# Transformer layer: top-k sparse causal attention, cross-attention and quantised feed-forward

A Trainium2 kernel in Tile, and a series of changes to it. Each change is traced through the code, then its result is given.

The kernel first computes per-token importance weights and head scales, then runs causal self-attention over 16 sequences times 4 index heads, with the projections of the next sequence issued in pieces between those units. For each unit the Vector engine derives a key count from the variance of the gates and sorts the importance values, the Scalar engine takes the sign of every key against the threshold, and TensorE ranks tied keys by position with small BF16 matmuls in PSUM. Keys ranked past the count receive a large negative term in the score accumulation before the softmax. A cross-attention stage and a quantised feed-forward stage follow, the latter spilling its hidden activations to DRAM. Tiles come from tagged pools, and the framework derives the semaphore waits between accesses to them from the recorded reads and writes.

## The inputs

The reference program's inputs, by name, type and shape:

~~~text
x: float32 [16, 256, 512]
ctx_1024: float32 [16, 256, 512]
L0_attn_W_Iq: float32 [512, 128]
L0_attn_W_Ik: float32 [512, 128]
L0_attn_W_Iw: float32 [512, 4]
L0_attn_gate_bias: float32 [4]
L0_attn_head_bias: float32 [16]
L0_attn_W_q: float32 [512, 512]
L0_attn_W_k: float32 [512, 512]
L0_attn_W_v: float32 [512, 512]
L0_attn_W_gv: float32 [512, 512]
L0_attn_W_go: float32 [512, 512]
L0_attn_W_o: float32 [512, 512]
L0_attn_variance_ema: float32 []
L0_xattn_Wq: float32 [512, 512]
L0_xattn_Wkv: float32 [1024, 512]
L0_xattn_Wout: float32 [512, 512]
L0_xattn_lna_g: float32 [512]
L0_xattn_lna_b: float32 [512]
L0_xattn_lnb_g: float32 [32]
L0_xattn_lnb_b: float32 [32]
L0_xattn_Wqh: float32 [32, 32]
L0_xattn_bqh: float32 [32]
L0_xattn_Wkh: float32 [32, 32]
L0_xattn_bkh: float32 [32]
L0_xattn_Wvh: float32 [32, 32]
L0_xattn_bvh: float32 [32]
L0_xattn_theta: float32 []
L0_xattn_threshold: float32 []
L0_xattn_factor: float32 []
L0_xattn_temp: float32 []
L0_ffn_W_in: float32 [512, 2048]
L0_ffn_b_in: float32 [2048]
L0_ffn_W_out: float32 [2048, 512]
L0_ffn_b_out: float32 [512]
~~~

## The kernel

This version passes the check below. Parts that the changes do not touch are left out, as marked.

~~~python
import math
from contextlib import ExitStack
import numpy as np
import concourse.bass as bass
import concourse.tile as tile
from concourse import bass_isa, mybir
from concourse.masks import make_identity
from concourse._compat import with_exitstack
F32 = mybir.dt.float32
BF16 = mybir.dt.bfloat16
I32 = mybir.dt.int32
AF = mybir.ActivationFunctionType
ALU = mybir.AluOpType
AX = mybir.AxisListType
PSUM = bass.MemoryType.PSUM
DRAM = bass.MemoryType.DRAM
P = 128
B, T, C = 16, 256, 512
NTOK = B * T
NT = NTOK // P
H, HD, IH = 16, 32, 4
HPI = H // IH
KC = C // P
W0, W1 = 128, 256
SEG = W0 + W1
SEGS = ((0, W0), (W0, W1))
ES = 16
FF = 2048
NF = FF // P
EPS = 1e-5
K_BASE, K_MIN = 256.0, 32.0
SINK = 4
MAGIC = 12582912.0
TWO23 = 8388608.0
NEG = -1.0e30
LOGIT_MIN = -87.33
FAR = 512.0
RANK0 = 31
TWO40 = 2.0**40
SCALE = 1.0 / math.sqrt(HD)
SHORT = 64
EXP_LOW, EXP_HIGH = -87.8, 88.8
TINY = 2.0**-126
LOW12 = -4096
class Kernel:
    def __init__(self, ctx, tc, ap):
        self.ctx, self.tc, self.nc, self.ap = ctx, tc, tc.nc, ap
        self.n = 0
    def pool(self, name, bufs=1, space=None, stack=None):
        kw = {"space": space} if space is not None else {}
        return (stack or self.ctx).enter_context(self.tc.tile_pool(name=name, bufs=bufs, **kw))
    def t(self, pool, shape, tag, dtype=F32, bufs=None):
        self.n += 1
        return pool.tile(list(shape), dtype, tag=tag, name=f"{tag}_{self.n}", bufs=bufs)
    def constants(self):
        nc, ap = self.nc, self.ap
        cp = self.cp = self.pool("const")
        self.ident = self.t(cp, [P, P], "ident")
        make_identity(nc, self.ident)
        self.ident_bf = self.t(cp, [P, P], "ident_bf", BF16)
        nc.vector.tensor_copy(self.ident_bf, self.ident)
        self.neg_ident = self.t(cp, [P, P], "neg_ident", BF16)
        nc.vector.tensor_scalar_mul(self.neg_ident, self.ident, NEG)
        with ExitStack() as st:
            self.key_constants(cp, self.pool("setup", stack=st))
        self.seen = self.t(cp, [P, 2, HPI], "seen")
        nc.gpsimd.iota(self.seen, pattern=[[P, 2], [0, HPI]], base=1, channel_multiplier=1,
                       allow_small_or_imprecise_dtypes=True)
        self.half_row = self.t(cp, [P, 2, HPI], "half_row")
        for i, (o, w) in enumerate(SEGS):
            nc.gpsimd.memset(self.half_row[:, i, :], w / 2)
        self.half_neg = self.t(cp, [P, IH * HPI], "half_neg")
        nc.gpsimd.memset(self.half_neg, -0.5)
        self.swap = self.t(cp, [P, P], "swap")
        nc.sync.dma_start(self.swap, ap["c_swap"])
    def key_constants(self, cp, tp):
        nc = self.nc
        causal = self.causal = self.t(cp, [P, SEG], "causal")
        nc.gpsimd.memset(causal, 1.0)
        for i, (o, w) in enumerate(SEGS):
            seg = causal[:, o : o + w]
            nc.gpsimd.affine_select(
                out=seg, in_=seg, pattern=[[-1, w]], compare_op=ALU.is_ge,
                fill=0.0, base=P * i, channel_multiplier=1,
            )
        self.shift = self.t(cp, [P, SEG], "shift")
        nc.vector.tensor_scalar_add(self.shift, causal, -1.0)
        for o, _ in SEGS:
            nc.vector.scalar_tensor_tensor(
                self.shift[:, o : o + SINK], causal[:, o : o + SINK], 2.0,
                self.shift[:, o : o + SINK], op0=ALU.mult, op1=ALU.add,
            )
        self.rank = self.t(cp, [P, W1 - RANK0], "rank")
        nc.gpsimd.iota(self.rank, pattern=[[1, W1 - RANK0]], base=RANK0 + 1, channel_multiplier=0,
                       allow_small_or_imprecise_dtypes=True)
        self.far = self.t(cp, [P, P], "far", BF16)
        nc.vector.tensor_scalar_mul(self.far, self.ident, -FAR)
        full = self.t(tp, [P, 2, W1], "tie_f")
        nc.gpsimd.memset(full, -0.5)
        for n in range(2):
            nc.gpsimd.affine_select(
                out=full[:, n, :], in_=full[:, n, :], pattern=[[1, W1]], compare_op=ALU.is_ge,
                fill=0.5, base=-P * n, channel_multiplier=-1,
            )
        self.order = self.t(cp, [P, 2, W1], "order", BF16)
        nc.vector.tensor_copy(self.order, full)
        self.one = self.t(cp, [1, P], "one", BF16)
        nc.vector.memset(self.one, 1.0)
        level = self.t(tp, [1, SEG], "tie_l")
        for o, w in SEGS:
            nc.gpsimd.iota(level[:, o : o + w], pattern=[[1, w]], base=1 - w // 2, channel_multiplier=0,
                           allow_small_or_imprecise_dtypes=True)
        self.level = self.t(cp, [1, SEG], "level", BF16)
        nc.vector.tensor_copy(self.level, level)
    def rows(self, name, n):
        return self.ap[name].rearrange("a n -> (a n)").partition_broadcast(P)
    def two_sum(self, a, b, s, e, t):
        v = self.nc.vector
        v.tensor_add(s, a, b)
        v.tensor_sub(t, s, a)
        v.tensor_sub(e, b, t)
        v.tensor_sub(t, s, t)
        v.tensor_sub(t, a, t)
        v.tensor_add(e, e, t)
    def split(self, x, hi, lo):
        v = self.nc.vector
        v.tensor_scalar(hi.bitcast(I32), x.bitcast(I32), LOW12, None, op0=ALU.bitwise_and)
        v.tensor_sub(lo, x, hi)
    def sigmoid(self, pool, z, out, n):
        v = self.nc.vector
        tl = lambda tag, dt=F32: self.t(pool, [P, n], "sg_" + tag, dt)
        y, k, t, r, p, a, b, c, d = (tl(x) for x in ("y", "k", "t", "r", "p", "a", "b", "c", "d"))
        v.tensor_scalar(y, z, -1.0, EXP_LOW, op0=ALU.mult, op1=ALU.max)
        v.tensor_scalar_min(y, y, EXP_HIGH)
        v.tensor_scalar(t, y, 1.4426950408889634, 0.5, op0=ALU.mult, op1=ALU.add)
# ... lines 136 to 167 left out
    def gates(self):
        nc, ap = self.nc, self.ap
        v, g = nc.vector, nc.gpsimd
        NO = NT * IH
        self.wc = self.t(self.cp, [P, NO + H], "wc")
        self.w = self.wc[:, :NO].rearrange("p (n h) -> p n h", h=IH)
        self.ch = self.wc[:, NO:]
        with ExitStack() as st:
            p1 = self.pool("g1", 1, stack=st)
            self.load_x(p1, [self.sequence(b) for b in range(B)])
            p2 = self.pool("g2", 2, stack=st)
            wb = self.t(p1, [P, C, IH], "wb")
            nc.scalar.dma_start(wb.rearrange("p k h -> p (k h)"),
                                ap["W_Iw"].rearrange("k h -> (k h)").partition_broadcast(P))
# ... lines 182 to 186 left out
            KK = 8
            for k0 in range(0, C, KK):
# ... lines 189 to 193 left out
                wk = wb[:, k0 : k0 + KK, :]
                wh = self.t(p2, [P, KK, IH], "wh")
                wl = self.t(p2, [P, KK, IH], "wl")
                v.tensor_scalar(wh.bitcast(I32), wk.bitcast(I32), LOW12, None, op0=ALU.bitwise_and)
                g.tensor_sub(wl, wk, wh)
# ... lines 199 to 227 left out
    def load_x(self, pool, src):
        nc = self.nc
        self.x = self.t(pool, [P, NT, C], "x")
        for b in range(B):
            eng = nc.scalar if b % 2 else nc.sync
            eng.dma_start(self.x[:, 2 * b : 2 * b + 2, :], src[b])
    def sequence(self, b):
        return self.ap["x"].rearrange("(n p) c -> p n c", p=P)[:, 2 * b : 2 * b + 2, :]
    def attention(self):
# ... lines 237 to 239 left out
        with ExitStack() as st:
# ... lines 241 to 246 left out
            few = self.t(wp, [P, 1], "few", I32)
            nc.vector.tensor_reduce(top, self.kscale, AX.X, ALU.max)
            nc.vector.tensor_scalar(few, top, 4.0 * SHORT, None, op0=ALU.is_le)
            flag = nc.values_load(few[0:1, 0:1], min_val=0, max_val=1)
            with self.tc.If(flag == 1) as cmp:
                self.attend_all(SHORT)
            with cmp.Else():
                self.attend_all(W1)
    def attend_all(self, depth):
        self.depth = depth
        units = [(b, i) for b in range(B) for i in range(IH)]
        proj, sel, work = {0: {}}, {}, []
        for step in self.project(0, proj[0]):
# ... lines 260 to 265 left out
        def products(count):
            for _ in range(count):
                while work and next(work[0], None) is None:
                    work.pop(0)
        for n in range(len(units) + 1):
# ... lines 271 to 306 left out
            if ahead:
                self.sort(ahead, 3, 4)
            if behind and i == IH - 1:
                work.append(self.out_projection(proj.pop(b), b))
            if n % IH == 0 and n // IH + 1 < B:
                proj[n // IH + 1] = {}
                work.append(self.project(n // IH + 1, proj[n // IH + 1]))
            if n % IH:
                products(4)
            sel.pop(n - 1, None)
        products(1000)
    def load_attention_weights(self, wp):
        nc, ap = self.nc, self.ap
        W = self.W = {}
        for n, name in enumerate(("W_Iq", "W_Ik", "W_q", "W_k", "W_v", "W_gv", "W_go", "W_o")):
            m = ap[name].shape[1]
            W[name] = self.t(wp, [P, KC, m], name)
            eng = nc.sync if n % 2 else nc.scalar
            eng.dma_start(W[name], ap[name].rearrange("(c p) m -> p c m", p=P))
        self.cos = self.t(wp, [P, T], "cos")
        self.sin = self.t(wp, [P, T], "sin")
        nc.sync.dma_start(self.cos, ap["c_cos"])
        nc.sync.dma_start(self.sin, ap["c_sin"])
        self.bias = self.t(wp, [P, IH], "bias")
        nc.sync.dma_start(self.bias, self.rows("gate_bias", IH))
        ema = self.t(wp, [P, 1], "ema")
        nc.sync.dma_start(ema, self.rows("variance_ema", 1))
        nc.vector.tensor_scalar_max(ema, ema, 1e-6)
        nc.vector.reciprocal(ema, ema)
        self.kscale = self.t(wp, [P, H], "kscale")
        nc.vector.tensor_mul(self.kscale, self.ch, self.ch)
        nc.vector.tensor_scalar(self.kscale, self.kscale, ema, K_BASE, op0=ALU.mult, op1=ALU.mult)
    def mm(self, out, lhsT, rhs, start=True, stop=True):
        self.nc.tensor.matmul(out, lhsT, rhs, start=start, stop=stop)
    def project(self, b, r):
        nc, W = self.nc, self.W
        v, g = nc.vector, nc.gpsimd
        xT = self.t(self.pj, [P, KC, T], "xT", bufs=1)
        nc.sync.dma_start(xT, self.ap["xT"].rearrange("(c p) n -> p c n", p=P)[:, :, b * T : (b + 1) * T])
        def product(name, c):
            ps = self.t(self.ps, [P, T], "mm", bufs=2)
            for k in range(KC):
                self.mm(ps, W[name][:, k, c * P : (c + 1) * P], xT[:, k, :], k == 0, k == KC - 1)
            return ps
        for name in ("Iq", "Ik"):
            r[name] = self.t(self.pj, [P, T], name)
            nc.scalar.copy(r[name], product("W_" + name, 0))
            yield True
        r["q"], r["k"] = (self.t(self.pj, [P, KC, T], n) for n in ("qT", "kT"))
        for c in range(KC):
            for name in ("q", "k"):
                raw = self.t(self.pj, [P, T], "raw")
                nc.scalar.copy(raw, product("W_" + name, c))
                yield True
                ps = self.t(self.ps, [P, T], "mm", bufs=2)
                self.mm(ps, self.swap, raw)
                rot = self.t(self.pj, [P, T], "rot")
                v.tensor_mul(rot, ps, self.sin)
                g.tensor_mul(raw, raw, self.cos)
                g.tensor_add(r[name][:, c, :], raw, rot)
        r["v"] = self.t(self.pj, [P, 2, C], "v")
        r["go"] = self.t(self.pj, [P, KC, T], "goT")
        gates = []
        for i in range(2):
            ps = self.t(self.ps, [P, C], "mm", bufs=2)
            for k in range(KC):
                self.mm(ps, xT[:, k, i * P : (i + 1) * P], W["W_gv"][:, k, :], k == 0, k == KC - 1)
            gate = self.t(self.pj, [P, C], "gate", bufs=1) if i == 0 else r["go"][:, 0:2, :].rearrange("p c t -> p (c t)")
            gates.append(gate)
            nc.scalar.activation(gate, ps, AF.Sigmoid)
            yield True
        for i in range(2):
            ps = self.t(self.ps, [P, C], "mm", bufs=2)
            for k in range(KC):
                self.mm(ps, xT[:, k, i * P : (i + 1) * P], W["W_v"][:, k, :], k == 0, k == KC - 1)
            v.tensor_mul(r["v"][:, i, :], ps, gates[i])
            yield True
        for c in range(KC):
            nc.scalar.activation(r["go"][:, c, :], product("W_go", c), AF.Sigmoid)
            yield True
    def importance(self, pj, b, i):
        nc = self.nc
        v = nc.vector
        h = slice(i * HD, (i + 1) * HD)
        ps = self.t(self.ps, [P, SEG], "mm", bufs=2)
        for s, (o, w) in enumerate(SEGS):
            self.mm(ps[:, o : o + w], pj["Iq"][h, s * P : (s + 1) * P], pj["Ik"][h, 0:w])
        gate = self.t(self.sp, [P, SEG], "gate", bufs=1)
        v.tensor_scalar(gate, ps, self.bias[:, i : i + 1], LOGIT_MIN, op0=ALU.add, op1=ALU.max)
        nc.scalar.activation(gate, gate, AF.Exp, scale=-1.0)
        nc.gpsimd.tensor_scalar(gate, gate, 1.0, 1.0, op0=ALU.add, op1=ALU.mult)
        v.reciprocal(gate, gate)
        stats = self.t(self.sp, [P, 2, 6], "stats")
        agg = self.t(self.sp, [P, 2, 2], "agg")
        for s, (o, w) in enumerate(SEGS):
            v.scalar_tensor_tensor(gate[:, o : o + w], gate[:, o : o + w], self.w[:, 2 * b + s, i : i + 1],
                                   self.causal[:, o : o + w], op0=ALU.mult, op1=ALU.mult)
            v.bn_stats(stats[:, s, :], gate[:, o : o + w])
            v.bn_aggr(agg[:, s, :], stats[:, s, :])
        sq = self.t(self.sp, [P, 1], "sq")
        v.tensor_scalar(sq, agg[:, 0, 0:1], agg[:, 0, 0:1], 0.25, op0=ALU.mult, op1=ALU.mult)
        v.scalar_tensor_tensor(agg[:, 0, 1:2], agg[:, 0, 1:2], 0.5, sq, op0=ALU.mult, op1=ALU.add)
        u = self.t(self.sp, [P, SEG], "u")
        nc.gpsimd.tensor_add(u, gate, self.shift)
        return dict(i=i, u=u, var=agg[:, :, 1], sorted=[self.t(self.sp, [P, min(w, self.depth)], f"sorted{s}")
                                                        for s, (o, w) in enumerate(SEGS)],
                    rest=self.t(self.sp, [P, SEG], "rest", bufs=1))
    def scaled(self, sel):
        vv = sel["vv"] = self.t(self.sp, [P, HPI, SEG], "vv", bufs=1)
        for j in range(HPI):
            h = sel["i"] * HPI + j
            self.nc.gpsimd.tensor_scalar(vv[:, j, :], sel["u"], self.ch[:, h : h + 1], TINY, op0=ALU.mult, op1=ALU.max)
    def sort(self, sel, part, parts):
        v = self.nc.vector
        for (o, w), list_ in zip(SEGS, sel["sorted"]):
            last = min(w, self.depth) // 8
            n = last // parts
            for r in range(part * n, (part + 1) * n):
                src = (sel["u"] if r == 0 else sel["rest"])[:, o : o + w]
                top = list_[:, 8 * r : 8 * r + 8]
                v.max(top, src)
                if r + 1 < last:
                    v.match_replace(sel["rest"][:, o : o + w], top, src, -4.0)
    def thresholds(self, sel):
        v = self.nc.vector
        shape = [P, 2, HPI]
        heads = slice(sel["i"] * HPI, (sel["i"] + 1) * HPI)
        per_row = lambda a: a.unsqueeze(1).to_broadcast(shape)
        k, r, up, thr = (self.t(self.sp, shape, n) for n in ("k", "kr", "kup", "thr"))
        v.tensor_mul(k, sel["var"].unsqueeze(2).to_broadcast(shape), per_row(self.kscale[:, heads]))
        v.tensor_scalar(r, k, TWO23, -TWO23, op0=ALU.add, op1=ALU.add)
        v.tensor_tensor(up, r, k, op=ALU.is_gt)
        v.tensor_sub(k, r, up)
        v.tensor_scalar_max(k, k, K_MIN)
        for s, (o, w) in enumerate(SEGS):
            n = min(w, self.depth) - RANK0
            wide = [P, HPI, n]
            hit = self.t(self.sp, wide, f"hit{s}", bufs=1)
            v.tensor_tensor(hit, self.rank[:, 0:n].unsqueeze(1).to_broadcast(wide),
                            k[:, s, :].unsqueeze(2).to_broadcast(wide), op=ALU.is_equal)
            v.tensor_mul(hit, hit, sel["sorted"][s][:, RANK0:].unsqueeze(1).to_broadcast(wide))
            v.tensor_reduce(thr[:, s, :], hit, AX.X, ALU.add)
        v.tensor_mul(thr, thr, per_row(self.ch[:, heads]))
        v.tensor_scalar(thr, thr, TINY, -TWO40, op0=ALU.max, op1=ALU.mult)
        v.tensor_tensor(k, k, self.seen, op=ALU.min)
        v.tensor_sub(k, k, self.half_row)
        sel["k"], sel["thr"] = k, thr
    def compare(self, sel):
        sign = sel["sign"] = self.t(self.sp, [P, HPI, SEG], "sign", BF16)
        total = sel["signs"] = self.t(self.sp, [P, 2, HPI], "signs")
        for j in range(HPI):
            for s, (o, w) in enumerate(SEGS):
                self.nc.scalar.activation(sign[:, j, o : o + w], sel["vv"][:, j, o : o + w], AF.Sign,
                                          bias=sel["thr"][:, s, j : j + 1], scale=TWO40,
                                          accum_out=total[:, s, j : j + 1])
    def limits(self, sel):
        v = self.nc.vector
        sel["limit"] = self.t(self.sp, [P, 2, HPI], "limit")
        v.scalar_tensor_tensor(sel["limit"], sel["signs"], 0.5, sel["k"], op0=ALU.mult, op1=ALU.subtract)
    def tied(self, sel, part):
        nc = self.nc
        if part == 0:
            sel["off"] = self.t(self.sp, [P, HPI, SEG], "off", BF16, bufs=1)
        ps = self.t(self.ps, [P, 2, SEG], "w", BF16, bufs=2)
        for k in range(2):
            for n in range(3):
                nc.tensor.transpose(ps[:, k, n * P : (n + 1) * P], sel["sign"][:, 2 * part + k, n * P : (n + 1) * P],
                                    self.ident_bf)
        nc.scalar.activation(sel["off"][:, 2 * part : 2 * part + 2, :], ps, AF.Square)
    def dropped(self, sel, j):
        nc = self.nc
        if j == 0:
            sel["drop"] = self.t(self.sp, [P, HPI, SEG], "drop", BF16)
        ps = self.t(self.ps, [P, SEG], "w", bufs=2)
        off = sel["off"][:, j, :]
        self.mm(ps, self.far, sel["sign"][:, j, :], True, False)
        self.mm(ps, self.one, self.level, False, False)
        self.mm(ps[:, 0:P], off[:, 0:P], self.order[:, 0, 0:P], False, False)
        self.mm(ps[:, P:SEG], off[:, P : 2 * P], self.order[:, 0, :], False, False)
        self.mm(ps[:, P:SEG], off[:, 2 * P : SEG], self.order[:, 1, :], False, True)
        for s, (o, w) in enumerate(SEGS):
            nc.scalar.activation(sel["drop"][:, j, o : o + w], ps[:, o : o + w], AF.Relu,
                                 bias=sel["limit"][:, s, j : j + 1])
    def scores(self, pj, sel):
        i = sel["i"]
        ps = sel["sc"] = self.t(self.ps, [P, HPI, C], "sc", bufs=1)
        for j in range(HPI):
            self.mm(ps[:, j, 0:SEG], self.neg_ident, sel["drop"][:, j, :], True, False)
        for s, (o, w) in enumerate(SEGS):
            for j in range(HPI):
                d = slice(j * HD, (j + 1) * HD)
                self.mm(ps[:, j, o : o + w], pj["q"][d, i, s * P : (s + 1) * P], pj["k"][d, i, 0:w], False, s == 1)
    def maxima(self, sel):
        v = self.nc.vector
        nmax = sel["nmax"] = self.t(self.sp, [P, 2, HPI], "nmax")
        for s, (o, w) in enumerate(SEGS):
            v.tensor_reduce(nmax[:, s, :], sel["sc"][:, :, o : o + w], AX.X, ALU.max)
        v.tensor_scalar_mul(nmax, nmax, -SCALE)
    def exponentials(self, sel):
        p = sel["p"] = self.t(self.sp, [P, HPI, SEG], "p", bufs=1)
        total = sel["total"] = self.t(self.sp, [P, 2, HPI], "total")
        for j in range(HPI):
            for s, (o, w) in enumerate(SEGS):
                self.nc.scalar.activation(p[:, j, o : o + w], sel["sc"][:, j, o : o + w], AF.Exp,
                                          bias=sel["nmax"][:, s, j : j + 1], scale=SCALE,
                                          accum_out=total[:, s, j : j + 1])
    def normalise(self, sel):
        self.nc.vector.reciprocal(sel["total"], sel["total"])
        for j in range(HPI):
            for s, (o, w) in enumerate(SEGS):
                part = sel["p"][:, j, o : o + w]
                self.nc.gpsimd.tensor_scalar(part, part, sel["total"][:, s, j : j + 1], 1.0, op0=ALU.mult, op1=ALU.mult)
    def attend(self, pj, sel):
        nc, i = self.nc, sel["i"]
        pT = self.t(self.sp, [P, HPI, SEG], "pT", bufs=1)
        for j in range(HPI):
            ps = self.t(self.ps, [P, SEG], "w", bufs=2)
            for n in range(3):
                nc.tensor.transpose(ps[:, n * P : (n + 1) * P], sel["p"][:, j, n * P : (n + 1) * P], self.ident)
            nc.scalar.copy(pT[:, j, :], ps)
        av = self.t(self.ps, [P, T], "w", bufs=2)
        for part in range(2):
            for j in range(HPI):
                d = slice(j * HD, (j + 1) * HD)
                cols = slice((i * HPI + j) * HD, (i * HPI + j + 1) * HD)
                if part == 0:
                    self.mm(av[d, :], pj["v"][:, 0, cols], pT[:, j, 0:T], True, False)
                else:
                    self.mm(av[d, P:T], pj["v"][:, 1, cols], pT[:, j, T:SEG], False, True)
        if i == 0:
            pj["av"] = self.t(self.pj, [P, KC, T], "avT", bufs=1)
        nc.vector.tensor_mul(pj["av"][:, i, :], av, pj["go"][:, i, :])
    def out_projection(self, pj, b):
        xs = self.t(self.pj, [P, 2, C], "xs", bufs=1)
        self.nc.sync.dma_start(xs, self.sequence(b))
        for s in range(2):
            ps = self.t(self.ps, [P, C], "mm", bufs=2)
            for k in range(KC):
                self.mm(ps, pj["av"][:, k, s * P : (s + 1) * P], self.W["W_o"][:, k, :], k == 0, k == KC - 1)
            self.nc.vector.tensor_add(xs[:, s, :], xs[:, s, :], ps)
            self.layer_norm(self.sp, xs[:, s, :], xs[:, s, :])
            yield True
        self.nc.sync.dma_start(self.mid[b], xs)
    def layer_norm(self, pool, out, x):
        nc = self.nc
        st = self.t(pool, [P, 6], "ln_s")
        ag = self.t(pool, [P, 2], "ln_a")
        nc.vector.bn_stats(st, x)
        nc.vector.bn_aggr(ag, st)
        nc.vector.tensor_scalar_add(ag[:, 1:2], ag[:, 1:2], EPS)
        nc.gpsimd.tensor_tensor(ag[:, 1:2], ag[:, 1:2], self.half_neg[:, 0:1], op=ALU.pow)
        nc.vector.tensor_scalar(out, x, ag[:, 0:1], ag[:, 1:2], op0=ALU.subtract, op1=ALU.mult)
    def cross(self):
        nc, ap = self.nc, self.ap
        v = nc.vector
        self.load_x(self.pool("x"), self.mid)
        with ExitStack() as st:
            self.wp = self.pool("w2", 1, stack=st)
            self.fp = self.pool("f2", 1, stack=st)
            self.ps = self.pool("ps2", 1, PSUM, stack=st)
# ... lines 567 to 600 left out
        def load(name, shape, src, eng):
            t = self.t(wp, shape, name)
            eng.dma_start(t, src)
            return t
# ... lines 605 to 659 left out
        def tmp(w, dt=F32):
            nonlocal n
            n += 1
            return self.t(wp, [P, w], f"rp{n}", dt)
# ... lines 664 to 691 left out
    def features(self, x, tag):
        nc = self.nc
        ps = self.t(self.ps, [P, KC, P], "tp", bufs=1)
        for c in range(KC):
            nc.tensor.transpose(ps[:, c, :], x[:, c * P : (c + 1) * P], self.ident)
        out = self.t(self.fp, [P, KC, P], tag)
        nc.scalar.copy(out, ps)
        return out
# ... lines 700 to 779 left out
    def focus_tile(self, g, xq, xkv, kept, change):
# ... lines 781 to 790 left out
        for it in range(3):
# ... lines 792 to 847 left out
            yield True
    def whole(self, x, scale, top):
        v = self.nc.vector
        v.tensor_scalar(x, x, scale, MAGIC, op0=ALU.mult, op1=ALU.add)
        v.tensor_scalar(x, x, -MAGIC, top, op0=ALU.add, op1=ALU.min)
    def scales(self, amax, scale, inv, top):
        v = self.nc.vector
        v.tensor_scalar_max(amax, amax, 1e-8)
        v.reciprocal(scale, amax)
        v.tensor_scalar_mul(scale, scale, top)
        v.tensor_scalar_mul(inv, amax, 1.0 / top)
    def tensor_scales(self, pool, part, tag):
        nc = self.nc
        one, amax, scale, inv = (self.t(pool, [P, 1], tag + n) for n in ("one", "amax", "scale", "inv"))
        nc.vector.tensor_reduce(one, part, AX.X, ALU.max)
        nc.gpsimd.partition_all_reduce(amax, one, P, bass_isa.ReduceOp.max)
        self.scales(amax, scale, inv, 32767.0)
        return scale, inv
# ... lines 866 to 887 left out
    def ffn(self, out):
        nc, ap = self.nc, self.ap
        v = nc.vector
        TB = 4
        NB = NT // TB
        with ExitStack() as st:
# ... lines 894 to 907 left out
            for n in range(NT):
                v.tensor_reduce(xmax[:, n : n + 1], self.x[:, n, :], AX.X, ALU.max, apply_absolute_value=True)
            xs, xi = self.tensor_scales(fp, xmax, "x")
            v.tensor_scalar(inv_in, inv_in, xi, None, op0=ALU.mult)
            hmax = self.t(fp, [P, NB * NF], "hmax")
            spilled = []
            with ExitStack() as s2:
                p2 = self.pool("up", 2, stack=s2)
                for b in range(NB):
                    xT = self.t(p2, [P, 2, KC, TB * P], "xT", BF16)
                    for n in range(TB):
                        xq = self.t(p2, [P, C], "xq")
                        v.tensor_scalar(xq, self.x[:, b * TB + n, :], xs, MAGIC, op0=ALU.mult, op1=ALU.add)
                        v.tensor_scalar(xq, xq, -MAGIC, 32767.0, op0=ALU.add, op1=ALU.min)
                        pt = self.t(ps, [P, KC, P], "tp")
                        for c in range(KC):
                            nc.tensor.transpose(pt[:, c, :], xq[:, c * P : (c + 1) * P], self.ident)
                        hi, lo = (xT[:, k, :, n * P : (n + 1) * P] for k in range(2))
                        nc.scalar.copy(hi, pt)
                        v.scalar_tensor_tensor(lo, pt, -32768.0, hi, op0=ALU.max, op1=ALU.subtract)
                    sp = self.t(dram, [P, NF, TB * P], f"h{b}")
                    spilled.append(sp)
                    for f in range(NF):
# ... lines 931 to 935 left out
                        h = self.t(p2, [P, TB * P], "h", bufs=4)
                        nc.scalar.activation(h, ph, AF.Gelu, bias=b_in[:, f : f + 1], scale=inv_in[:, f : f + 1])
                        n = b * NF + f
                        v.tensor_reduce(hmax[:, n : n + 1], h, AX.X, ALU.max, apply_absolute_value=True)
                        (nc.sync if f % 2 else nc.gpsimd).dma_start(sp[:, f, :], h)
            hs, hi = self.tensor_scales(fp, hmax, "h")
            v.tensor_scalar(inv_out, inv_out, hi, None, op0=ALU.mult)
            with ExitStack() as s2:
                p2 = self.pool("down", 3, stack=s2)
                for b in range(NB):
                    pd = [self.t(ps, [P, C], f"down{n}", bufs=1) for n in range(TB)]
                    Q = 4
                    for f0 in range(0, NF, Q):
                        h = self.t(p2, [P, Q, TB * P], "hq")
                        (nc.sync if (f0 // Q) % 2 else nc.scalar).dma_start(h, spilled[b][:, f0 : f0 + Q, :])
                        nc.scalar.activation(h, h, AF.Identity, bias=magic, scale=hs)
                        v.tensor_scalar(h, h, -MAGIC, 32767.0, op0=ALU.add, op1=ALU.min)
                        for f in range(Q):
                            v.tensor_scalar(h[:, f, :], h[:, f, :], -32768.0, inv_out[:, f0 + f : f0 + f + 1],
                                            op0=ALU.max, op1=ALU.mult)
                        part = [self.t(p2, [P, Q, TB * P], f"part{k}", BF16, bufs=2) for k in range(3)]
                        nc.scalar.copy(part[0], h)
                        v.tensor_sub(h, h, part[0])
                        nc.scalar.copy(part[1], h)
                        v.tensor_sub(part[2], h, part[1])
                        for n in range(TB):
# ... lines 962 to 965 left out
                    for n in range(TB):
                        xs = self.x[:, b * TB + n, :]
                        y = self.t(p2, [P, C], "y")
                        v.tensor_add(y, pd[n], b_out)
                        nc.gpsimd.tensor_add(y, y, xs)
                        self.layer_norm(p2, y, y)
                        nc.sync.dma_start(out[(b * TB + n) * P : (b * TB + n + 1) * P, :], y)
def rope_tables():
    dim = HD
    f = np.float32
    ext = 131072 / 4096
    scaled = f(10000.0 * ext ** (dim / (dim - 2)))
    idx = np.arange(0, dim, 2, dtype=f) / f(dim)
    inv = f(1.0) / scaled ** idx
    extra = f(1.0) / f(10000.0) ** idx
    wave = f(2.0 * math.pi) / extra
    ramp = np.clip((wave - f(1.0)) / f(31.0), f(0.0), f(1.0))
    scale = f(1.0) + f(31.0) * ramp
    fr = np.arange(T, dtype=f)[:, None] / scale[None, :] * inv[None, :]
    emb = np.concatenate([fr, fr], axis=1)[:, ::2]
    pair = (np.arange(P) % HD) // 2
    a = np.ascontiguousarray(emb[:, pair].T)
    return np.cos(a).astype(f), np.sin(a).astype(f)
def swap_matrix():
    m = np.zeros((P, P), np.float32)
    i = np.arange(0, P, 2)
    m[i + 1, i] = -1.0
    m[i, i + 1] = 1.0
    return m
def base_frequencies():
    mel = 2595.0 * np.log10(1.0 + 4000.0 / 200.0)
    lin = np.linspace(0.0, mel, HD // 2)
    fb = (200.0 * (10.0 ** (lin / 2595.0) - 1.0) / 1000.0).astype(np.float32)
    return np.ascontiguousarray(fb[(np.arange(P) % HD) // 2].reshape(P, 1))
@with_exitstack
def kernel_body(ctx, tc, ap, out):
    k = Kernel(ctx, tc, ap)
    k.constants()
    k.gates()
    k.attention()
    k.cross()
    k.ffn(out)
def layout(inputs):
    a = {n: np.asarray(v) for n, v in inputs.items()}
    attn = lambda n: a["L0_attn_" + n]
    xattn = lambda n: a["L0_xattn_" + n]
    ffn = lambda n: a["L0_ffn_" + n]
    row = lambda v: v.reshape(1, -1)
    per_head = lambda v: np.tile(v, P // HD).reshape(P, 1)
    def blocks(w):
        m = np.zeros((P, P), w.dtype)
        for i in range(0, P, HD):
            m[i : i + HD, i : i + HD] = w.T
        return m
    r = {"x": a["x"].reshape(NTOK, C), "xT": a["x"].reshape(NTOK, C).T, "ctx": a["ctx_1024"][:, :ES].reshape(B * ES, C)}
    for n in ("W_Iq", "W_Ik", "W_Iw", "W_q", "W_k", "W_v", "W_gv", "W_go", "W_o"):
        r[n] = attn(n)
    for n in ("gate_bias", "head_bias", "variance_ema"):
        r[n] = row(attn(n))
    for n in ("Wq", "Wkv", "Wout"):
# ... lines 1026 to 1029 left out
    for n in ("lna_g", "lna_b"):
        r[n] = xattn(n).reshape(KC, P).T
    for n in ("lnb_g", "lnb_b"):
        r[n] = per_head(xattn(n))
    for n in ("theta", "threshold", "factor", "temp"):
        r[n] = row(xattn(n))
    r["W_in"], r["W_out"] = ffn("W_in").T, ffn("W_out")
    r["b_in"], r["b_out"] = ffn("b_in").reshape(NF, P).T, row(ffn("b_out"))
    r["c_swap"], r["c_fb"] = swap_matrix(), base_frequencies()
    r["c_cos"], r["c_sin"] = rope_tables()
    return {n: np.ascontiguousarray(v) for n, v in r.items()}
def kernel(**inputs):
    import concourse.bacc as _bacc
    from concourse.bass_utils import run_bass_kernel_spmd as _run
    nc = _bacc.Bacc("TRN2", target_bir_lowering=False, num_devices=1)
    arrays, ap = {}, {}
    for n, a in layout(inputs).items():
        arrays[f"in_{n}_dram"] = a
        ap[n] = nc.dram_tensor(f"in_{n}_dram", a.shape, mybir.dt.from_np(a.dtype), kind="ExternalInput").ap()
    out = nc.dram_tensor("out_0_dram", (NTOK, C), F32, kind="ExternalOutput").ap()
    with tile.TileContext(nc) as tc:
        kernel_body(tc, ap, out)
    r = _run(nc, [arrays], core_ids=[0])
    return r.results[0]["out_0_dram"].reshape(B, T, C)
~~~

## The check

Each version is built for the chip and then run in the instruction-level simulator with its race detector on. The run must end, and the outputs must be finite and agree with the reference within bounds. A version can fail by a data race (a PSUM bank conflict among them), a semaphore race, a deadlock, NaN or inf, wrong values, a read of memory that it has not written, or a refusal by the build. The simulator fills memory that was never written with NaN and refuses most reads of bytes that still belong to an earlier tile. Tile gives a tile its slot at its first write; tiles of one tag take their slots in the order in which the code first writes them, while other ready work may be reordered; a deadlock over slots is found when the kernel is built.

## Change 1, to the kernel above

~~~diff
--- before.py
+++ after.py
@@ -34,7 +34,7 @@
 TWO23 = 8388608.0
 NEG = -1.0e30
 LOGIT_MIN = -87.33
-FAR = 512.0
+FAR = 1024.0
 RANK0 = 31
 TWO40 = 2.0**40
 SCALE = 1.0 / math.sqrt(HD)
@@ -66,9 +66,6 @@
         self.seen = self.t(cp, [P, 2, HPI], "seen")
         nc.gpsimd.iota(self.seen, pattern=[[P, 2], [0, HPI]], base=1, channel_multiplier=1,
                        allow_small_or_imprecise_dtypes=True)
-        self.half_row = self.t(cp, [P, 2, HPI], "half_row")
-        for i, (o, w) in enumerate(SEGS):
-            nc.gpsimd.memset(self.half_row[:, i, :], w / 2)
         self.half_neg = self.t(cp, [P, IH * HPI], "half_neg")
         nc.gpsimd.memset(self.half_neg, -0.5)
         self.swap = self.t(cp, [P, P], "swap")
@@ -96,22 +93,16 @@
         self.far = self.t(cp, [P, P], "far", BF16)
         nc.vector.tensor_scalar_mul(self.far, self.ident, -FAR)
         full = self.t(tp, [P, 2, W1], "tie_f")
-        nc.gpsimd.memset(full, -0.5)
+        nc.gpsimd.memset(full, -1.0)
         for n in range(2):
             nc.gpsimd.affine_select(
                 out=full[:, n, :], in_=full[:, n, :], pattern=[[1, W1]], compare_op=ALU.is_ge,
-                fill=0.5, base=-P * n, channel_multiplier=-1,
+                fill=1.0, base=-P * n, channel_multiplier=-1,
             )
+        nc.gpsimd.iota(full[0:1, 0, :], pattern=[[2, W1]], base=1 - W1, channel_multiplier=0,
+                       allow_small_or_imprecise_dtypes=True)
         self.order = self.t(cp, [P, 2, W1], "order", BF16)
         nc.vector.tensor_copy(self.order, full)
-        self.one = self.t(cp, [1, P], "one", BF16)
-        nc.vector.memset(self.one, 1.0)
-        level = self.t(tp, [1, SEG], "tie_l")
-        for o, w in SEGS:
-            nc.gpsimd.iota(level[:, o : o + w], pattern=[[1, w]], base=1 - w // 2, channel_multiplier=0,
-                           allow_small_or_imprecise_dtypes=True)
-        self.level = self.t(cp, [1, SEG], "level", BF16)
-        nc.vector.tensor_copy(self.level, level)
     def rows(self, name, n):
         return self.ap[name].rearrange("a n -> (a n)").partition_broadcast(P)
     def two_sum(self, a, b, s, e, t):
@@ -333,6 +324,8 @@
         nc.sync.dma_start(ema, self.rows("variance_ema", 1))
         nc.vector.tensor_scalar_max(ema, ema, 1e-6)
         nc.vector.reciprocal(ema, ema)
+        self.chf = self.t(wp, [P, H], "chf")
+        nc.vector.tensor_scalar_max(self.chf, self.ch, TINY)
         self.kscale = self.t(wp, [P, H], "kscale")
         nc.vector.tensor_mul(self.kscale, self.ch, self.ch)
         nc.vector.tensor_scalar(self.kscale, self.kscale, ema, K_BASE, op0=ALU.mult, op1=ALU.mult)
@@ -352,18 +345,18 @@
             r[name] = self.t(self.pj, [P, T], name)
             nc.scalar.copy(r[name], product("W_" + name, 0))
             yield True
-        r["q"], r["k"] = (self.t(self.pj, [P, KC, T], n) for n in ("qT", "kT"))
-        for c in range(KC):
-            for name in ("q", "k"):
-                raw = self.t(self.pj, [P, T], "raw")
-                nc.scalar.copy(raw, product("W_" + name, c))
+        turn = lambda a: a.unsqueeze(1).to_broadcast([P, KC, T])
+        for name in ("q", "k"):
+            out = r[name] = self.t(self.pj, [P, KC, T], name + "T")
+            for c in range(KC):
+                nc.scalar.copy(out[:, c, :], product("W_" + name, c))
                 yield True
-                ps = self.t(self.ps, [P, T], "mm", bufs=2)
-                self.mm(ps, self.swap, raw)
-                rot = self.t(self.pj, [P, T], "rot")
-                v.tensor_mul(rot, ps, self.sin)
-                g.tensor_mul(raw, raw, self.cos)
-                g.tensor_add(r[name][:, c, :], raw, rot)
+            rot = self.t(self.pj, [P, KC, T], "rot", bufs=1)
+            for k in range(2):
+                nc.sync.dma_start(rot[k::2], out[1 - k :: 2])
+            g.tensor_mul(out, out, turn(self.cos))
+            g.tensor_mul(rot, rot, turn(self.sin))
+            g.tensor_add(out, out, rot)
         r["v"] = self.t(self.pj, [P, 2, C], "v")
         r["go"] = self.t(self.pj, [P, KC, T], "goT")
         gates = []
@@ -415,7 +408,7 @@
         vv = sel["vv"] = self.t(self.sp, [P, HPI, SEG], "vv", bufs=1)
         for j in range(HPI):
             h = sel["i"] * HPI + j
-            self.nc.gpsimd.tensor_scalar(vv[:, j, :], sel["u"], self.ch[:, h : h + 1], TINY, op0=ALU.mult, op1=ALU.max)
+            self.nc.gpsimd.tensor_scalar(vv[:, j, :], sel["u"], self.chf[:, h : h + 1], TINY, op0=ALU.mult, op1=ALU.max)
     def sort(self, sel, part, parts):
         v = self.nc.vector
         for (o, w), list_ in zip(SEGS, sel["sorted"]):
@@ -449,7 +442,7 @@
         v.tensor_mul(thr, thr, per_row(self.ch[:, heads]))
         v.tensor_scalar(thr, thr, TINY, -TWO40, op0=ALU.max, op1=ALU.mult)
         v.tensor_tensor(k, k, self.seen, op=ALU.min)
-        v.tensor_sub(k, k, self.half_row)
+        v.tensor_scalar(k, k, 2.0, -float(W1), op0=ALU.mult, op1=ALU.add)
         sel["k"], sel["thr"] = k, thr
     def compare(self, sel):
         sign = sel["sign"] = self.t(self.sp, [P, HPI, SEG], "sign", BF16)
@@ -462,7 +455,7 @@
     def limits(self, sel):
         v = self.nc.vector
         sel["limit"] = self.t(self.sp, [P, 2, HPI], "limit")
-        v.scalar_tensor_tensor(sel["limit"], sel["signs"], 0.5, sel["k"], op0=ALU.mult, op1=ALU.subtract)
+        v.tensor_sub(sel["limit"], sel["signs"], sel["k"])
     def tied(self, sel, part):
         nc = self.nc
         if part == 0:
@@ -480,7 +473,6 @@
         ps = self.t(self.ps, [P, SEG], "w", bufs=2)
         off = sel["off"][:, j, :]
         self.mm(ps, self.far, sel["sign"][:, j, :], True, False)
-        self.mm(ps, self.one, self.level, False, False)
         self.mm(ps[:, 0:P], off[:, 0:P], self.order[:, 0, 0:P], False, False)
         self.mm(ps[:, P:SEG], off[:, P : 2 * P], self.order[:, 0, :], False, False)
         self.mm(ps[:, P:SEG], off[:, 2 * P : SEG], self.order[:, 1, :], False, True)
@@ -985,7 +977,8 @@
     emb = np.concatenate([fr, fr], axis=1)[:, ::2]
     pair = (np.arange(P) % HD) // 2
     a = np.ascontiguousarray(emb[:, pair].T)
-    return np.cos(a).astype(f), np.sin(a).astype(f)
+    sign = np.where(np.arange(P) % 2, f(1.0), f(-1.0)).reshape(P, 1)
+    return np.cos(a).astype(f), sign * np.sin(a).astype(f)
 def swap_matrix():
     m = np.zeros((P, P), np.float32)
     i = np.arange(0, P, 2)
~~~

The change doubles the units of the tie ranking, moves the level row into row 0 of `order`, floors the head scale at `TINY` in `chf`, and replaces the `swap` matmul by partition-strided DMAs with a signed sine table. Two things are to be checked: whether row 0 of `off` is one for every query, and whether `rot` holds each partition's pair partner before `out` is scaled in place.

`shift` gives column 0 a +2 at every query, since `causal` keeps it on all 128 partitions. `k` is at least `K_MIN` = 32 and only four columns carry +2, so the ranked value is an unseen key's -1 or a weighted gate, which the `4.0 * SHORT` test takes to lie in [0, 1]. Column 0 of `vv` is thus at least twice `chf`, while the threshold, with `ch` not negative, is at most `max(ch, TINY)`. Its sign is 1, and so is row 0 of `off` in the two blocks multiplied with `order[:, 0, :]`.

That row adds 2c - 255, exact in BF16. All rows of `order` then sum to 0 in segment 1 and -128 in segment 0, where `limit`, built with 256, is 128 higher. A tied key gets 2(rank - k), at most 512 in size, under `FAR`.

`rot[k::2]` is read from `out[1 - k :: 2]`, stepping partitions in dim 0, where the Trainium skill's page "DMA: Bandwidth & Descriptors" says partitions are taken from. Scaling `out` overwrites what both DMAs read, so the framework makes it wait. The sine is negated on even partitions, giving -x[i+1] and x[i].

Verdict: it passes the check.

Result: the version passed the check.

## Change 2, to the kernel above

~~~diff
--- before.py
+++ after.py
@@ -449,7 +449,7 @@
         v.tensor_mul(thr, thr, per_row(self.ch[:, heads]))
         v.tensor_scalar(thr, thr, TINY, -TWO40, op0=ALU.max, op1=ALU.mult)
         v.tensor_tensor(k, k, self.seen, op=ALU.min)
-        v.tensor_sub(k, k, self.half_row)
+        v.tensor_scalar(k, k, 2.0, -float(W1), op0=ALU.mult, op1=ALU.add)
         sel["k"], sel["thr"] = k, thr
     def compare(self, sel):
         sign = sel["sign"] = self.t(self.sp, [P, HPI, SEG], "sign", BF16)
~~~

The change has `thresholds` double `k` and subtract `W1` from it, where it subtracted `half_row` before. Two things are to be checked: whether `sel["k"]` has the scale and offset that `limits` needs beside half of `signs`, and whether the `limit` added in `dropped` agrees in units with `level` and `order`.

`signs` is the count above the threshold minus the count below. With g keys above, e tied and w columns, half of it is g + e/2 - w/2. `limits` subtracts `sel["k"]`, which must therefore be k - w/2 to leave g + e/2 - k. The new line stores 2k - 256. `limit` comes out too high by 192 - k in segment 0 and by 128 - k in segment 1.

In `dropped`, `level` steps by 1 per column and `order` holds 0.5 and -0.5. Together they give the t-th tied key t - e/2, in single units, so the relu should see g + t - k.

The key whose value became `thr` has sign 0, because both sides carry the same head scale and `TWO40`. Take query 127 of the first tile with k = 32: the key of rank 32 should get 0 and gets 160, and every other tied key is positive too. In segment 1 the excess is 96. `scores` multiplies those positive `drop` values by -1e30, so keys that should be kept leave the softmax.

Verdict: it gives wrong values.

Result: the version gave wrong values.

~~~text
output 0 (16, 256, 512): relative error 9.822e-01 (under 2e-2 is asked for); farthest at (6, 203, 260): 3.3659679889678955 for -2.4175853729248047
~~~

## Change 3, on top of change 1

~~~diff
--- before.py
+++ after.py
@@ -97,12 +97,18 @@
         for n in range(2):
             nc.gpsimd.affine_select(
                 out=full[:, n, :], in_=full[:, n, :], pattern=[[1, W1]], compare_op=ALU.is_ge,
-                fill=1.0, base=-P * n, channel_multiplier=-1,
+                fill=0.5, base=-P * n, channel_multiplier=-1,
             )
-        nc.gpsimd.iota(full[0:1, 0, :], pattern=[[2, W1]], base=1 - W1, channel_multiplier=0,
-                       allow_small_or_imprecise_dtypes=True)
         self.order = self.t(cp, [P, 2, W1], "order", BF16)
         nc.vector.tensor_copy(self.order, full)
+        self.one = self.t(cp, [1, P], "one", BF16)
+        nc.vector.memset(self.one, 1.0)
+        level = self.t(tp, [1, SEG], "tie_l")
+        for o, w in SEGS:
+            nc.gpsimd.iota(level[:, o : o + w], pattern=[[1, w]], base=1 - w // 2, channel_multiplier=0,
+                           allow_small_or_imprecise_dtypes=True)
+        self.level = self.t(cp, [1, SEG], "level", BF16)
+        nc.vector.tensor_copy(self.level, level)
     def rows(self, name, n):
         return self.ap[name].rearrange("a n -> (a n)").partition_broadcast(P)
     def two_sum(self, a, b, s, e, t):
~~~

The change sets the `affine_select` fill of `full` to 0.5, removes the iota that wrote its first row, and builds `one` and `level` again. Two things are to be checked: whether the key-position term that the ranking needs reaches `ps` in `dropped`, and whether the two values in `order` weigh earlier and later keys in the units of `limit`.

In the version it starts from, `dropped` issues the `far` product and then three products of `off` with `order`. The new `one` and `level` are written in `key_constants`, but no matmul of `dropped` takes them. The position term travelled in row 0 of `order`, as 2c - 255, and the removed iota was its writer. Row 0 now holds only -1.0, so the position term does not reach `ps`.

`full` is still set to -1.0 where the column is at or after the key, and is now 0.5 elsewhere. `limit` is in doubled units, `signs` minus (2k - 256), which needs 1 and -1.

In segment 0 the rows of `order` sum to -(c + 1) + 0.5(127 - c) = 62.5 - 1.5c. For the tied key of rank k, t-th of e tied, adding `limit` gives 190.5 - 1.5c + 0.5(e - t). It should be 0. It is positive for every column before 127, so the relu marks a key that must be kept, and `scores` adds -1e30 times that value. The attention output is wrong.

Verdict: it gives wrong values.

Result: the version gave wrong values.

~~~text
output 0 (16, 256, 512): relative error 9.977e-01 (under 2e-2 is asked for); farthest at (13, 164, 17): -3.3776590824127197 for 2.526888847351074
~~~

## Change 4, to the kernel above

~~~diff
--- before.py
+++ after.py
@@ -462,7 +462,7 @@
     def limits(self, sel):
         v = self.nc.vector
         sel["limit"] = self.t(self.sp, [P, 2, HPI], "limit")
-        v.scalar_tensor_tensor(sel["limit"], sel["signs"], 0.5, sel["k"], op0=ALU.mult, op1=ALU.subtract)
+        v.tensor_sub(sel["limit"], sel["signs"], sel["k"])
     def tied(self, sel, part):
         nc = self.nc
         if part == 0:
~~~

The change makes `limits` subtract `sel["k"]` from the whole of `sel["signs"]` instead of from half of it. Two things are to be checked: whether `signs` and `sel["k"]` are in the same units where they are subtracted, and whether `limit` combines with `level` and `order` in `dropped` so that the relu is zero exactly for the kept keys.

`sel["k"]` is k minus `half_row`, that is k - w/2, in units of one key. `signs` is g - l for g keys above the threshold and l below; with e tied, g + l + e = w, so only half of `signs` is g + e/2 - w/2. One key moving from below to above changes `signs` by 2 and the needed term by 1. The whole of `signs` leaves `limit` off by `signs` / 2.

`level` and `order` give the t-th tied key t - e/2. The relu therefore sees g + t - k + `signs` / 2 instead of g + t - k.

Ties can be many, because 1 + exp(-x) rounds to 1.0 in fp32 once x passes about 17 and such keys share one value. Take segment 1 with k = 32, the four sinks above, 100 keys tied and 152 below. `signs` is -148 and `limit` is -148 + 96 = -52, where 22 is needed. Tied key t gets t - 102 instead of t - 28. All 100 give 0 and are kept, not 28. Where `signs` is positive, keys within k are dropped instead.

Verdict: it gives wrong values.

Result: the version gave wrong values.

~~~text
output 0 (16, 256, 512): relative error 6.977e-01 (under 2e-2 is asked for); farthest at (1, 244, 271): 2.2279698848724365 for -3.0225419998168945
~~~

## Change 5, to the kernel above

~~~diff
--- before.py
+++ after.py
@@ -399,8 +399,8 @@
         stats = self.t(self.sp, [P, 2, 6], "stats")
         agg = self.t(self.sp, [P, 2, 2], "agg")
         for s, (o, w) in enumerate(SEGS):
-            v.scalar_tensor_tensor(gate[:, o : o + w], gate[:, o : o + w], self.w[:, 2 * b + s, i : i + 1],
-                                   self.causal[:, o : o + w], op0=ALU.mult, op1=ALU.mult)
+            v.tensor_scalar(gate[:, o : o + w], gate[:, o : o + w], self.w[:, 2 * b + s, i : i + 1], TINY,
+                            op0=ALU.mult, op1=ALU.max)
             v.bn_stats(stats[:, s, :], gate[:, o : o + w])
             v.bn_aggr(agg[:, s, :], stats[:, s, :])
         sq = self.t(self.sp, [P, 1], "sq")
~~~

The change replaces the multiplication of `gate` by `causal` in `importance` with a floor at `TINY`, keeping the multiplication by `self.w`. Two things are to be checked: whether the columns of `gate` past the query contribute nothing material to `bn_stats`, and whether the values that `u` holds there rank below every key that the query may see.

In segment 0, query p has 127 - p columns past it, and segment 1 has as many. The removed line multiplied them by `causal`, which is 0 there. The new one leaves them at gate times `self.w`; the floor at `TINY` only raises values near zero. `v.bn_stats(stats[:, s, :], gate[:, o : o + w])` covers all w columns, so future keys enter the mean and the variance.

Take p = 63 with gates alternating between 0 and 1, `self.w` at 1 and `kscale` at 256. Masked, 32 of 256 values are 1, the variance is 7/64 and the count 28, which `K_MIN` lifts to 32. Unmasked, 64 are 1, the variance is 3/16 and the count is 48.

In `u` the unseen columns get a `shift` of -1. A weighted gate of at most 1 leaves them at or below 0, under seen keys of at least `TINY`, and `scaled` floors them at `TINY`. The ranking holds. The count does not: `thresholds` reads the wrong `var`, picks another sorted entry, and the query attends to the wrong number of keys.

Verdict: it gives wrong values.

Result: the version gave wrong values.

~~~text
output 0 (16, 256, 512): relative error 6.414e-02 (under 2e-2 is asked for); farthest at (13, 205, 76): -0.10662669688463211 for -2.087252378463745
~~~

## Change 6, to the kernel above

~~~diff
--- before.py
+++ after.py
@@ -33,7 +33,7 @@
 MAGIC = 12582912.0
 TWO23 = 8388608.0
 NEG = -1.0e30
-LOGIT_MIN = -87.33
+BIG = 3.0e38
 FAR = 512.0
 RANK0 = 31
 TWO40 = 2.0**40
@@ -75,7 +75,7 @@
         nc.sync.dma_start(self.swap, ap["c_swap"])
     def key_constants(self, cp, tp):
         nc = self.nc
-        causal = self.causal = self.t(cp, [P, SEG], "causal")
+        causal = self.t(tp, [P, SEG], "causal")
         nc.gpsimd.memset(causal, 1.0)
         for i, (o, w) in enumerate(SEGS):
             seg = causal[:, o : o + w]
@@ -83,6 +83,8 @@
                 out=seg, in_=seg, pattern=[[-1, w]], compare_op=ALU.is_ge,
                 fill=0.0, base=P * i, channel_multiplier=1,
             )
+        self.unseen = self.t(cp, [P, SEG], "unseen", BF16)
+        nc.vector.tensor_scalar(self.unseen, causal, -1.0, 1.0, op0=ALU.mult, op1=ALU.add)
         self.shift = self.t(cp, [P, SEG], "shift")
         nc.vector.tensor_scalar_add(self.shift, causal, -1.0)
         for o, _ in SEGS:
@@ -327,8 +329,9 @@
         self.sin = self.t(wp, [P, T], "sin")
         nc.sync.dma_start(self.cos, ap["c_cos"])
         nc.sync.dma_start(self.sin, ap["c_sin"])
-        self.bias = self.t(wp, [P, IH], "bias")
-        nc.sync.dma_start(self.bias, self.rows("gate_bias", IH))
+        self.neg_bias = self.t(wp, [P, IH], "neg_bias")
+        nc.sync.dma_start(self.neg_bias, self.rows("gate_bias", IH))
+        nc.vector.tensor_scalar_mul(self.neg_bias, self.neg_bias, -1.0)
         ema = self.t(wp, [P, 1], "ema")
         nc.sync.dma_start(ema, self.rows("variance_ema", 1))
         nc.vector.tensor_scalar_max(ema, ema, 1e-6)
@@ -389,18 +392,18 @@
         v = nc.vector
         h = slice(i * HD, (i + 1) * HD)
         ps = self.t(self.ps, [P, SEG], "mm", bufs=2)
+        self.mm(ps, self.neg_ident, self.unseen, True, False)
         for s, (o, w) in enumerate(SEGS):
-            self.mm(ps[:, o : o + w], pj["Iq"][h, s * P : (s + 1) * P], pj["Ik"][h, 0:w])
+            self.mm(ps[:, o : o + w], pj["Iq"][h, s * P : (s + 1) * P], pj["Ik"][h, 0:w], False, s == 1)
         gate = self.t(self.sp, [P, SEG], "gate", bufs=1)
-        v.tensor_scalar(gate, ps, self.bias[:, i : i + 1], LOGIT_MIN, op0=ALU.add, op1=ALU.max)
-        nc.scalar.activation(gate, gate, AF.Exp, scale=-1.0)
-        nc.gpsimd.tensor_scalar(gate, gate, 1.0, 1.0, op0=ALU.add, op1=ALU.mult)
+        nc.scalar.activation(gate, ps, AF.Exp, bias=self.neg_bias[:, i : i + 1], scale=-1.0)
+        v.tensor_scalar(gate, gate, BIG, 1.0, op0=ALU.min, op1=ALU.add)
         v.reciprocal(gate, gate)
         stats = self.t(self.sp, [P, 2, 6], "stats")
         agg = self.t(self.sp, [P, 2, 2], "agg")
         for s, (o, w) in enumerate(SEGS):
-            v.scalar_tensor_tensor(gate[:, o : o + w], gate[:, o : o + w], self.w[:, 2 * b + s, i : i + 1],
-                                   self.causal[:, o : o + w], op0=ALU.mult, op1=ALU.mult)
+            v.tensor_scalar(gate[:, o : o + w], gate[:, o : o + w], self.w[:, 2 * b + s, i : i + 1], TINY,
+                            op0=ALU.mult, op1=ALU.max)
             v.bn_stats(stats[:, s, :], gate[:, o : o + w])
             v.bn_aggr(agg[:, s, :], stats[:, s, :])
         sq = self.t(self.sp, [P, 1], "sq")
~~~

The change masks future keys by accumulating `neg_ident` times `unseen` into the logits, feeds `Exp` straight from PSUM, caps its result at `BIG`, and floors the weighted `gate` at `TINY`. Two things are to be checked: whether masked columns of `gate` stay finite and negligible in `bn_stats` and `u`, and whether both segments' `Iq` and `Ik` products add onto the mask in `ps`.

`unseen` is 1 in 127 - p columns of each segment: 8,128 elements per segment, 16,256 of the 49,152 in `ps`. The first matmul puts about -1e30 there. The activation has `scale=-1.0`, so its argument in those columns is near +1e30, and fp32 exp overflows above 88.72. Every masked element of `gate` is stored as +inf, whatever the inputs. With the floor gone, seen logits far enough below zero overflow in the same instruction. `BIG` enters only in the following `v.tensor_scalar`, after the infinities are written.

The mask matmul opens the group over 384 fp32 columns, 1,536 bytes of one 2 KiB bank, on all 128 partitions. The segment products pass `False` as start. By the Trainium skill's page "PSUM — Partial Sum Buffer", such a matmul adds where the written bit is set, which it is for every column. That place holds.

By arithmetic the min would give 3.0e38, and the reciprocal and the `TINY` floor would make the masked gates negligible. The check's rule against infinities is broken at the output of `Exp`.

Verdict: it produces NaN or inf.

Result: the version produced NaN or inf.

~~~text
NonfiniteError: dt.float32@mm_568_2442_set:[[384, 128], [1, 384]]_acted has 18982 nonfinite elements, 38.61897786458333%
~~~
